# A change to a kernel

A Trainium2 kernel in raw Bass. Each change is traced through the code before it is run; then its result is given, and at the end why.

## The inputs

The reference program's inputs, by name, type and shape:

~~~text
L0_attn_x: float32 [8, 512, 128]
L0_attn_Wq: float32 [128, 128]
L0_attn_bq: float32 [128]
L0_attn_Wk: float32 [128, 128]
L0_attn_bk: float32 [128]
L0_attn_Wv: float32 [128, 128]
L0_attn_bv: float32 [128]
L0_attn_Wo: float32 [128, 128]
L0_attn_bo: float32 [128]
L0_ffn_g1: float32 [128]
L0_ffn_be1: float32 [128]
L0_ffn_mix_w: float32 [128, 128]
L0_ffn_mix_b: float32 [128]
L0_ffn_g2: float32 [128]
L0_ffn_be2: float32 [128]
L0_ffn_router_w: float32 [128, 8]
L0_ffn_w1: float32 [8, 128, 512]
L0_ffn_b1: float32 [8, 512]
L0_ffn_w2: float32 [8, 512, 128]
L0_ffn_b2: float32 [8, 128]
L0_c: float32 [8, 128]
L0_wmod: float32 [128, 768]
L1_attn_phase: float32 [4, 128]
L1_attn_Wq: float32 [128, 512]
L1_attn_bq: float32 [512]
L1_attn_Wk: float32 [128, 512]
L1_attn_bk: float32 [512]
L1_attn_Wv: float32 [128, 512]
L1_attn_bv: float32 [512]
L1_attn_Wo: float32 [512, 128]
L1_attn_bo: float32 [128]
L1_ffn_Wqkv: float32 [6, 128, 3072]
L1_ffn_q_scale: float32 [6, 64]
L1_ffn_k_scale: float32 [6, 64]
L1_ffn_Wo: float32 [6, 1024, 128]
L1_ffn_ln_g: float32 [6, 128]
L1_ffn_ln_b: float32 [6, 128]
L1_ffn_W1: float32 [6, 128, 682]
L1_ffn_b1: float32 [6, 682]
L1_ffn_W2: float32 [6, 341, 128]
L1_ffn_b2: float32 [6, 128]
L1_c: float32 [8, 128]
L1_wmod: float32 [128, 768]
~~~

## The kernel

This version passes the check below. Parts that the changes do not touch are left out, as marked.

~~~python
from contextlib import ExitStack
import numpy as np
import concourse.bass as bass
from concourse import mybir
F32 = mybir.dt.float32
BF16 = mybir.dt.bfloat16
ACT = mybir.ActivationFunctionType
ALU = mybir.AluOpType
AX_X = mybir.AxisListType.X
B, T, D = 8, 512, 128
P = 128
TT = T // P
EPS = 1e-5
BANK = 512
NEG = -1e30
H0, HD0 = 16, 8
E0, F0 = 8, 512
H1, HD1, TB = 4, 128, 32
DEPTH, H2, HD2, WIN = 6, 16, 64, 32
INNER = H2 * HD2
QK_SCALE = 8.0
DI = 341
PADW = WIN + 1
XW = PADW + T
LN_RANGE = 2.0 ** 20
def constants():
    f = np.float32
    c = {}
    c["ident"] = np.eye(P, dtype=f)
    c["mean"] = np.full((P, P), 1.0 / P, f)
    c["center"] = (np.eye(P) - 1.0 / P).astype(f)
    half = HD0 // 2
    inv = (1.0 / f(10000.0) ** (np.arange(0, HD0, 2, dtype=f) / f(HD0))).astype(f)
    ang = (np.arange(T, dtype=f)[:, None] * inv[None, :]).astype(f)
    d = np.arange(P) % HD0
    c["cos0"] = np.cos(ang).astype(f).T[d % half].copy()
    c["sin0"] = (np.sin(ang).astype(f).T[d % half] * np.where(d < half, -1, 1)[:, None]).astype(f)
    other = np.arange(P) + np.where(d < half, half, -half)
# ... lines 39 to 50 stand in the diff
    q = (np.arange(P) % WIN)[:, None]
    k = np.arange(2 * WIN)[None, :]
    ok = (q <= k) & (q >= k - WIN)
    first = ok & ((np.arange(P)[:, None] >= 64) | (k >= WIN))
    c["mask2"] = np.concatenate([np.where(ok, 0, NEG), np.where(first, 0, NEG)], 1).astype(f)
    hf = np.arange(0, HD2, 2, dtype=f)
    inv = (1.0 / f(10000.0) ** (hf / f(HD2))).astype(f)
    tok = np.arange(T, dtype=f)
    ang = (tok[:, None] * inv[None, :]).astype(f)
    ang = np.concatenate([ang, ang], 1)
    base = ((hf + f(0.4 * HD2)) / f(1.4 * HD2)).astype(f)
    power = ((tok - T // 2) / f(WIN // 2)).astype(f)
    scale = (base[None, :] ** power[:, None]).astype(f)
    scale = np.concatenate([scale, scale], 1)
    sign = np.where(np.arange(HD2) < HD2 // 2, -1, 1).astype(f)
    cos, sin = np.cos(ang).astype(f), (np.sin(ang) * sign).astype(f)
    co = np.stack([cos * scale, cos / scale], 1).reshape(TT, P, 2, HD2).transpose(1, 0, 2, 3)
    si = np.stack([sin * scale, sin / scale], 1).reshape(TT, P, 2, HD2).transpose(1, 0, 2, 3)
    c["cos2"] = np.ascontiguousarray(co.reshape(P, -1)).astype(f)
    c["sin2"] = np.ascontiguousarray(si.reshape(P, -1)).astype(f)
    return c
def column(v):
    return v.rearrange("(p one) -> p one", one=1)
def across(v, n=P):
    return v.partition_broadcast(n)
class Core:
    def __init__(self, nc, ctx):
        self.nc, self.ctx = nc, ctx
    def sb(self, ctx, name, shape, dt=F32):
        return ctx.enter_context(self.nc.sbuf_tensor(name, shape, dt))
    def ps(self, ctx, name, shape, dt=F32):
        return ctx.enter_context(self.nc.psum_tensor(name, shape, dt))
    def sem(self, name):
        return self.ctx.enter_context(self.nc.semaphore(name))
def prelude(core, A, C):
    nc = core.nc
    loaded, small, cast = core.sem("x_loaded"), core.sem("small_loaded"), core.sem("pick_loaded")
    turned, taken = core.sem("x_turned"), core.sem("x_taken")
    silu_ready, silu_turned, silu_t_ready = core.sem("silu_ready"), core.sem("silu_turned"), core.sem("silu_t_ready")
    mod_done, gate_step = core.sem("mod_done"), core.sem("gate_step")
    w_turned, w_taken = core.sem("w_turned"), core.sem("w_taken")
    bias_turned = core.sem("bias_turned")
    S = core
    with ExitStack() as ctx:
        xt = core.sb(ctx, "x_tokens", [P, B * TT, P])
        cc = core.sb(ctx, "cond", [B, 2, P])
        sc = core.sb(ctx, "cond_silu", [B, 2, P])
        sct = core.sb(ctx, "cond_silu_t", [P, 2, B])
        wmod = core.sb(ctx, "wmod", [P, 2, 6 * P])
        w4 = core.sb(ctx, "w_l0", [P, 4, P])
        sg = core.sb(ctx, "gate_sign", [P, 2 * B])
        ab = core.sb(ctx, "gate_size", [P, 2 * B])
        ra = core.sb(ctx, "gate_raw", [P, 2 * B])
        px = core.ps(ctx, "px", [P, 4, BANK])
# ... lines 105 to 111 stand in the diff
                for g in range(4):
                    sp.dma_start(xt[:, 8 * g:8 * g + 8, :],
                                 A["L0_attn_x"].rearrange("b t d -> (b t) d")[1024 * g:1024 * g + 1024, :]
                                 .rearrange("(n p) d -> p n d", p=P)).then_inc(loaded, 16)
                for n, ap in (("L0_attn_bk", S.bq[:, 1:2]), ("L0_attn_bq", S.bq[:, 0:1]), ("L0_attn_bo", S.bo0[:, :])):
                    sp.dma_start(ap, column(A[n])).then_inc(small, 16)
                sp.dma_start(S.bv0[:, :], across(A["L0_attn_bv"])).then_inc(small, 16)
                sp.wait_ge(loaded, 64)
                sp.wait_ge(small, 16 * NSMALL)
            @block.gpsimd
            def _(pool):
                pool.dma_start(S.pick[:, :, :].rearrange("p h m -> p (h m)"), C["pick"]).then_inc(cast, 16)
                pool.dma_start(S.identb[:, :], C["ident"]).then_inc(cast, 16)
                pool.memset(S.xa[:, :, 0:PADW], 0.0)
                pool.memset(S.xb[:, :, 0:PADW], 0.0)
                pool.wait_ge(cast, 32)
            @block.tensor
            def _(pe):
                pe.wait_ge(small, 16 * NSMALL)
                pe.wait_ge(silu_ready, 1)
                for l in range(2):
                    tr = pe.transpose(pm[:, 0, 8 * l:8 * l + 8], sc[:, l, :], S.ident[0:B, 0:B])
                tr.then_inc(silu_turned, 1)
                pe.transpose(pw[:, 0, 0:128], w4[:, 0, :], S.ident[:, :])
                pe.transpose(pw[:, 0, 128:256], w4[:, 1, :], S.ident[:, :])
                pe.transpose(pw[:, 0, 256:384], w4[:, 2, :], S.ident[:, :])
                pe.transpose(pw[:, 0, 384:512], w4[:, 3, :], S.ident[:, :]).then_inc(w_turned, 1)
                pe.matmul(pw[:, 1, 0:128], w4[:, 0, :], S.swap0[:, :], start=True, stop=True)
                pe.matmul(pw[:, 1, 128:256], w4[:, 1, :], S.swap0[:, :], start=True, stop=True)
                pe.matmul(pw[:, 1, 256:258], S.swap0[:, :], S.bq[:, 0:2], start=True, stop=True).then_inc(w_turned, 1)
                pe.wait_ge(silu_t_ready, 1)
                for l in range(2):
                    for j in range(6):
                        at = (l * 6 + j) * B
                        mm = pe.matmul(pm[:, 1, at:at + B], wmod[:, l, P * j:P * j + P], sct[:, l, :],
                                       start=True, stop=True)
                mm.then_inc(mod_done, 1)
                pe.wait_ge(loaded, 64)
                for n in range(B * TT // 4):
                    if n >= 4:
                        pe.wait_ge(taken, n - 3)
                    for c in range(4):
                        tr = pe.transpose(px[:, n % 4, P * c:P * c + P], xt[:, 4 * n + c, :], S.ident[:, :])
                    tr.then_inc(turned, 1)
# ... lines 156 to 162 stand in the diff
                    act.dma_start(wmod[:, l, :], A[f"L{l}_wmod"]).then_inc(small, 16)
                for i, n in enumerate(names):
                    act.dma_start(w4[:, i, :], A[n]).then_inc(small, 16)
                act.wait_ge(small, 16 * NSMALL)
                act.activation(sc[:, :, :], cc[:, :, :], ACT.Silu).then_inc(silu_ready, 1)
                for n in range(B * TT // 4):
                    act.wait_ge(turned, n + 1)
                    act.activation(S.xr[:, n, :], px[:, n % 4, :], ACT.Identity).then_inc(taken, 1)
            @block.vector
            def _(dve):
                dve.wait_ge(silu_turned, 1)
                dve.tensor_copy(sct[:, :, :].rearrange("p l b -> p (l b)"), pm[:, 0, 0:2 * B]).then_inc(silu_t_ready, 1)
                dve.wait_ge(w_turned, 1)
                dve.tensor_copy(S.w0[:, 0:4, :].rearrange("p n m -> p (n m)"), pw[:, 0, :])
                dve.wait_ge(w_turned, 2)
                dve.tensor_copy(S.w0[:, 4:6, :].rearrange("p n m -> p (n m)"), pw[:, 1, 0:256])
                dve.tensor_copy(S.bq[:, 2:4], pw[:, 1, 256:258])
                dve.wait_ge(mod_done, 1)
                m = pm[:, 1, 0:12 * B].rearrange("p (l j b) -> p l j b", l=2, j=6)
                for j in (0, 3):
                    dve.tensor_copy(S.mod[:, :, j, :], m[:, :, j, :])
                for j in (1, 4):
                    dve.tensor_scalar(S.mod[:, :, j, :], m[:, :, j, :], 1.0, None, ALU.add)
                n = 0
                for j in (2, 5):
                    raw = ra[:, :].rearrange("p (l b) -> p l b", l=2)
                    sgn, size = sg[:, :].rearrange("p (l b) -> p l b", l=2), ab[:, :].rearrange("p (l b) -> p l b", l=2)
                    for ins in (lambda: dve.tensor_scalar(sgn, m[:, :, j, :], 0.0, 2.0, ALU.is_ge, ALU.mult),
                                lambda: dve.tensor_scalar(sgn, sgn, 1.0, None, ALU.subtract),
                                lambda: dve.tensor_copy(raw, m[:, :, j, :]),
                                lambda: dve.scalar_tensor_tensor(out=size, in0=raw, scalar=-1.0, in1=raw, op0=ALU.mult, op1=ALU.max),
                                lambda: dve.tensor_scalar(size, size, 0.25, None, ALU.max),
                                lambda: dve.tensor_tensor(S.mod[:, :, j, :], sgn, size, ALU.mult)):
                        ins().then_inc(gate_step, 1)
                        n += 1
                        dve.wait_ge(gate_step, n)
def norm_stage(core, source, target, scale, shift, batches=B):
    nc, S = core.nc, core
    U = 4
    S.norms += 1
    tag = f"norm{S.norms}"
    centered, squared, var_done, ln_step, rstd_ready, scaled, done = S.norm_sems
    def stage(before):
        with ExitStack() as ctx:
            pc = core.ps(ctx, tag + "_pc", [P, U, BANK])
            pv = core.ps(ctx, tag + "_pv", [P, U, BANK])
            work = core.sb(ctx, tag + "_work", [P, U, T])
            with nc.Block() as block:
                @block.tensor
                def _(pe):
                    for r in range(batches // U):
                        for u in range(U):
                            b = U * r + u
                            if b >= U:
# ... lines 217 to 241 left out
                def _(dve):
                    for b in range(batches):
                        u = b % U
                        dve.wait_ge(rstd_ready, before + b + 1)
                        dve.tensor_tensor(work[:, u, :], pc[:, u, :], work[:, u, :], ALU.mult).then_inc(scaled, 1)
                        dve.wait_ge(scaled, before + b + 1)
                        dve.tensor_scalar(target(b), work[:, u, :], scale(b), shift(b), ALU.mult, ALU.add).then_inc(done, 1)
    return stage
def attention0(core):
    nc, S = core.nc, core
    names = ("proj_done rope_step q_ready parts_step v_done v_ready rep_done rep_taken score_done max_ready maxt_done "
             "part_step rows_ready gated st_done exp_done pv_done o_ready ot_done onorm_step of_done of_ready y_done "
             "x_ready hs_ready zeroed sel_ready").split()
    sm = {n: core.sem("a0_" + n) for n in names}
    NS = H0 * TT
    NE = NS // 2
    GH = 4
    NP = 3
    KR = NP * NP * HD0
    MR = 96
    KM = MR + NP
    with ExitStack() as ctx:
        hs = core.sb(ctx, "a0_hs", [P, T])
        ta, tb = core.sb(ctx, "a0_ta", [P, 2, T]), core.sb(ctx, "a0_tb", [P, 2, T])
        qk = core.sb(ctx, "a0_qk", [P, 2, T])
        rest = core.sb(ctx, "a0_rest", [P, 2, T])
        parts = core.sb(ctx, "a0_parts", [P, NP, 2, T], BF16)
        sel = core.sb(ctx, "a0_sel", [P, 2, NP, H0, KR], BF16)
        qs = core.sb(ctx, "a0_stacked", [P, 2, H0, T], BF16)
        vv = core.sb(ctx, "a0_v", [P, TT, H0, 32])
        mx = core.sb(ctx, "a0_max", [P, TT, H0])
        rem = core.sb(ctx, "a0_rem", [H0, 2, T])
        mid = core.sb(ctx, "a0_mid", [H0, T], BF16)
        mb = core.sb(ctx, "a0_maxparts", [96, T], BF16)
        pt = core.sb(ctx, "a0_probs", [P, 4, T])
        os_ = core.sb(ctx, "a0_o", [P, 2, T])
        rc = core.sb(ctx, "a0_rsum", [P, TT, GH])
        on = core.sb(ctx, "a0_onorm", [P, TT, P])
        of = core.sb(ctx, "a0_of", [P, T])
        tx = core.sb(ctx, "a0_tx", [P, T])
        ring = core.ps(ctx, "a0_ring", [P, 4, BANK])
        og = core.ps(ctx, "a0_og", [P, 2, BANK])
        t1 = core.ps(ctx, "a0_t1", [P, BANK])
        t2 = core.ps(ctx, "a0_t2", [P, BANK])
        with nc.Block() as block:
            def sequences(eng, one):
                with eng.Fori(0, B - 1) as b:
                    one(b, False)
                one(B - 1, True)
            def head_of(n):
                return n // (GH * TT), n // GH % TT, n % GH
            @block.gpsimd
            def _(pool):
                pool.memset(vv[:, :, :, :].rearrange("p c h m -> p (c h m)"), 0.0).then_inc(sm["zeroed"], 1)
# ... lines 296 to 305 stand in the diff
                    pool.tensor_copy(hs[:, :], S.h[:, b + 1, :]).then_inc(sm["hs_ready"], 1)
            @block.sync
            def _(sp):
                def rows(b, last):
                    sp.wait_ge(sm["part_step"], b * 6 + 6)
                    for i in range(NP):
                        sp.dma_start(qs[MR + i:MR + i + 1, 0, :, :],
                                     mb[32 * i:32 * i + H0, :]).then_inc(sm["rows_ready"], 16)
                sequences(sp, rows)
            @block.tensor
            def _(pe):
                def project(b, i):
                    if i == 0:
                        pe.wait_ge(sm["hs_ready"], b + 1)
                    else:
                        pe.wait_ge(sm["rope_step"], b * 4 + i)
                    pe.matmul(t2[:, :], S.w0[:, (0, 4, 1, 5)[i], :], hs[:, :], start=True, stop=True).then_inc(sm["proj_done"], 1)
                def one(b, last):
                    pe.wait_ge(sm["onorm_step"], b * 8 + 1)
                    for c in range(TT):
                        mm = pe.matmul(t1[:, P * c:P * c + P], hs[:, P * c:P * c + P], S.w0[:, 2, :], start=True, stop=True)
                    mm.then_inc(sm["v_done"], 1)
                    def stack(h):
                        if h == 0:
                            pe.wait_ge(sm["parts_step"], b * 4 + 4)
                            pe.wait_ge(sm["o_ready"], b * 4 + 1)
                        else:
                            pe.wait_ge(sm["rep_taken"], b * H0 + h)
                        for x in range(2):
                            for i in range(NP):
                                mm = pe.matmul(og[0:KR, x, :], sel[:, x, i, h, :], parts[:, i, x, :], start=(i == 0),
                                               stop=(i == NP - 1))
                        mm.then_inc(sm["rep_done"], 1)
                    def largest(h):
                        pe.wait_ge(sm["rep_taken"], b * H0 + h + 1)
                        for c in range(TT):
                            n = h * TT + c
                            if n >= 4 and n % 2 == 0:
                                pe.wait_ge(sm["max_ready"], b * NE + (n - 4) // 2 + 1)
                            pe.matmul(ring[:, n % 4, :], qs[0:KR, 0, h, P * c:P * c + P], qs[0:KR, 1, h, :], start=True,
                                      stop=True).then_inc(sm["score_done"], 1)
                    pe.wait_ge(sm["exp_done"], b * NE + 1)
                    for h in range(H0 + 1):
                        if h < H0:
                            stack(h)
                        if h:
                            largest(h - 1)
                    pe.wait_ge(sm["max_ready"], b * NE + NE)
                    pe.wait_ge(sm["x_ready"], b + 1)
                    for c in range(TT):
                        tr = pe.transpose(t2[0:H0, P * c:P * c + P], mx[:, c, :], S.ident[:, :])
                    tr.then_inc(sm["maxt_done"], 1)
                    pe.wait_ge(sm["rows_ready"], b * 16 * NP + 16 * NP)
                    def scores(n):
                        g, c, j = head_of(n)
                        if n >= 4 and n % 2 == 0:
                            pe.wait_ge(sm["exp_done"], b * NE + (n - 4) // 2 + 2)
                        pe.matmul(ring[:, n % 4, :], qs[0:KM, 1, GH * g + j, P * c:P * c + P], qs[0:KM, 0, GH * g + j, :],
                                  start=True, stop=True).then_inc(sm["st_done"], 1)
                    def weighted(n):
                        g, c, j = head_of(n)
                        pe.wait_ge(sm["exp_done"], b * NE + n // 2 + 2)
                        if n == 0:
                            pe.wait_ge(sm["v_ready"], b + 1)
                        if g >= 2 and n % (GH * TT) == 0:
                            pe.wait_ge(sm["o_ready"], b * 4 + g)
                        pe.matmul(og[32 * j:32 * j + 32, g % 2, :], vv[:, c, GH * g + j, :], pt[:, n % 4, :], start=(c == 0),
                                  stop=(c == TT - 1)).then_inc(sm["pv_done"], 1)
                    def turn_out(g):
                        pe.wait_ge(sm["o_ready"], b * 4 + g + 2)
                        if g:
                            pe.wait_ge(sm["onorm_step"], b * 8 + 2 * g + 1)
                        for c in range(TT):
                            tr = pe.transpose(t1[:, P * c:P * c + P], os_[:, g % 2, P * c:P * c + P], S.ident[:, :])
                        tr.then_inc(sm["ot_done"], 1)
                    LAG = 4
                    for n in range(NS + LAG):
                        if n < NS:
                            scores(n)
                        if n >= LAG:
                            weighted(n - LAG)
                        if n % (GH * TT) == 8 and n > GH * TT:
                            turn_out(n // (GH * TT) - 1)
                        if not last and n in (5, 9, 13, 17):
                            project(b + 1, n // 4 - 1)
                    turn_out(3)
                    pe.wait_ge(sm["onorm_step"], b * 8 + 9)
                    if not last:
                        pe.wait_ge(sm["rope_step"], b * 4 + 8)
                    for c in range(TT):
                        tr = pe.transpose(t2[:, P * c:P * c + P], on[:, c, :], S.ident[:, :])
                    tr.then_inc(sm["of_done"], 1)
                    pe.wait_ge(sm["of_ready"], b + 1)
# ... lines 399 to 406 stand in the diff
                def one(b, last):
                    def copy_out(g):
                        act.wait_ge(sm["pv_done"], b * NS + GH * TT * (g + 1))
                        if g >= 2:
                            act.wait_ge(sm["ot_done"], b * 4 + g - 1)
                        act.activation(os_[:, g % 2, :], og[:, g % 2, :], ACT.Identity).then_inc(sm["o_ready"], 1)
                    for h in range(H0):
                        act.wait_ge(sm["rep_done"], b * H0 + h + 1)
                        act.activation(qs[0:KR, :, h, :], og[0:KR, :, :], ACT.Identity).then_inc(sm["rep_taken"], 1)
                    for m in range(NE):
                        act.wait_ge(sm["st_done"], b * NS + 2 * m + 2)
                        if m >= 2:
                            act.wait_ge(sm["pv_done"], b * NS + 2 * m - 2)
                        s = 2 * m % 4
                        act.activation(pt[:, s:s + 2, :], ring[:, s:s + 2, :], ACT.Exp,
                                       scale=float(HD0) ** -0.5).then_inc(sm["exp_done"], 1)
                        if m % 8 == 3 and m > 8:
                            copy_out(m // 8 - 1)
                    copy_out(3)
                    act.wait_ge(sm["of_done"], b + 1)
                    act.activation(of[:, :], t2[:, :], ACT.Identity).then_inc(sm["of_ready"], 1)
# ... lines 428 to 434 stand in the diff
                def prepare(b):
                    for i in range(2):
                        for half, (table, out) in enumerate(((S.cos0, ta), (S.sin0, tb))):
                            dve.wait_ge(sm["proj_done"], b * 4 + 2 * i + half + 1)
                            at = 2 * half + i
                            dve.scalar_tensor_tensor(out=out[:, i, :], in0=t2[:, :], scalar=S.bq[:, at:at + 1], in1=table[:, :],
                                                     op0=ALU.add, op1=ALU.mult).then_inc(sm["rope_step"], 1)
                    dve.wait_ge(sm["rope_step"], b * 4 + 4)
                    dve.tensor_tensor(qk[:, :, :], ta[:, :, :], tb[:, :, :], ALU.add).then_inc(sm["q_ready"], 1)
                    dve.wait_ge(sm["q_ready"], b + 1)
                    dve.tensor_copy(parts[:, 0, :, :], qk[:, :, :]).then_inc(sm["parts_step"], 1)
                    dve.wait_ge(sm["parts_step"], b * 4 + 1)
                    dve.tensor_tensor(rest[:, :, :], qk[:, :, :], parts[:, 0, :, :], ALU.subtract).then_inc(sm["parts_step"], 1)
                    dve.wait_ge(sm["parts_step"], b * 4 + 2)
                    dve.tensor_copy(parts[:, 1, :, :], rest[:, :, :]).then_inc(sm["parts_step"], 1)
                    dve.wait_ge(sm["parts_step"], b * 4 + 3)
                    dve.tensor_tensor(parts[:, 2, :, :], rest[:, :, :], parts[:, 1, :, :], ALU.subtract).then_inc(sm["parts_step"], 1)
                def one(b, last):
                    dve.wait_ge(sm["v_done"], b + 1)
                    dve.tensor_tensor(vv[:, :, :, 0:HD0], t1[:, :].rearrange("p (c h d) -> p c h d", c=TT, h=H0),
                                      S.bv0[:, :].rearrange("p (h d) -> p h d", h=H0).unsqueeze(1).broadcast_to([P, TT, H0, HD0]),
                                      ALU.add).then_inc(sm["v_ready"], 1)
                    for m in range(NE):
                        h, c = m // 2, m % 2 * 2
                        dve.wait_ge(sm["score_done"], b * NS + 2 * m + 2)
                        dve.tensor_reduce(mx[:, c:c + 2, h], ring[:, 2 * m % 4:2 * m % 4 + 2, :], AX_X, ALU.max,
                                          negate=True).then_inc(sm["max_ready"], 1)
                    dve.wait_ge(sm["maxt_done"], b + 1)
                    k = b * 6
                    dve.tensor_copy(mb[0:H0, :], t2[0:H0, :]).then_inc(sm["part_step"], 1)
                    dve.wait_ge(sm["part_step"], k + 1)
                    dve.tensor_tensor(rem[:, 0, :], t2[0:H0, :], mb[0:H0, :], ALU.subtract).then_inc(sm["part_step"], 1)
                    dve.wait_ge(sm["part_step"], k + 2)
                    dve.tensor_copy(mid[:, :], rem[:, 0, :]).then_inc(sm["part_step"], 1)
                    dve.wait_ge(sm["part_step"], k + 3)
                    dve.tensor_copy(mb[32:32 + H0, :], mid[:, :]).then_inc(sm["part_step"], 1)
                    dve.tensor_tensor(rem[:, 1, :], rem[:, 0, :], mid[:, :], ALU.subtract).then_inc(sm["part_step"], 1)
                    dve.wait_ge(sm["part_step"], k + 5)
                    dve.tensor_copy(mb[64:64 + H0, :], rem[:, 1, :]).then_inc(sm["part_step"], 1)
                    if not last:
                        prepare(b + 1)
                    for g in range(4):
                        dve.wait_ge(sm["ot_done"], b * 4 + g + 1)
                        t = t1[:, :].rearrange("p (c j m) -> p c j m", c=TT, j=GH)
                        dve.reciprocal(rc[:, :, :], t[:, :, :, HD0]).then_inc(sm["onorm_step"], 1)
                        dve.wait_ge(sm["onorm_step"], b * 8 + 2 * g + 2)
                        o = on[:, :, GH * HD0 * g:GH * HD0 * (g + 1)].rearrange("p c (j d) -> p c j d", j=GH)
                        dve.tensor_tensor(o, t[:, :, :, 0:HD0], rc[:, :, :].unsqueeze(3).broadcast_to([P, TT, GH, HD0]),
                                          ALU.mult).then_inc(sm["onorm_step"], 1)
                    dve.wait_ge(sm["y_done"], b + 1)
                    dve.tensor_scalar(tx[:, :], t2[:, :], S.bo0[:, 0:1], S.mod[:, 0, 2, bass.ds(b, 1)], ALU.add,
                                      ALU.mult).then_inc(sm["gated"], 1)
                    dve.wait_ge(sm["gated"], b + 1)
                    dve.tensor_tensor(S.xr[:, b, :], S.xr[:, b, :], tx[:, :], ALU.add).then_inc(sm["x_ready"], 1)
                dve.sem_inc(sm["onorm_step"], 1)
                dve.sem_inc(sm["x_ready"], 1)
                dve.memset(sel[:, :, :, :, :].rearrange("p x i h m -> p (x i h m)"), 0.0).then_inc(sm["sel_ready"], 1)
                dve.wait_ge(sm["sel_ready"], 1)
                heads = S.identb[:, :].rearrange("p (h d) -> p h d", h=H0).unsqueeze(2).broadcast_to([P, H0, NP, HD0])
                for i in range(NP):
                    for x in range(2):
# ... lines 496 to 502 stand in the diff
    nc, S = core.nc, core
    loaded, mixed, step, done = core.sem("mix_loaded"), core.sem("mix_done"), core.sem("mix_step"), core.sem("mix_added")
    with ExitStack() as ctx:
        w = core.sb(ctx, "mix_w", [P, P])
        bias = core.sb(ctx, "mix_b", [P, 1])
        tmp = core.sb(ctx, "mix_tmp", [P, 4, T])
        pm = core.ps(ctx, "mix_ps", [P, 4, BANK])
        with nc.Block() as block:
            @block.sync
            def _(sp):
                sp.dma_start(w[:, :], A["L0_ffn_mix_w"]).then_inc(loaded, 16)
                sp.dma_start(bias[:, :], column(A["L0_ffn_mix_b"])).then_inc(loaded, 16)
            @block.tensor
            def _(pe):
                pe.wait_ge(loaded, 32)
                for b in range(B):
                    if b >= 4:
                        pe.wait_ge(step, b - 3)
                    pe.matmul(pm[:, b % 4, :], w[:, :], S.xa[:, b, PADW:], start=True, stop=True).then_inc(mixed, 1)
            @block.vector
            def _(dve):
                dve.wait_ge(loaded, 32)
                for b in range(B):
                    dve.wait_ge(mixed, b + 1)
                    dve.scalar_tensor_tensor(out=tmp[:, b % 4, :], in0=pm[:, b % 4, :], scalar=bias[:, 0:1],
                                             in1=S.xa[:, b, PADW:], op0=ALU.add, op1=ALU.add).then_inc(step, 1)
                    dve.wait_ge(step, b + 1)
                    dve.tensor_tensor(S.h[:, b, :], S.h[:, b, :], tmp[:, b % 4, :], ALU.add).then_inc(done, 1)
def router_stage(core, A, comb, b1t, b2t):
    nc, S = core.nc, core
    loaded = core.sem("rt_loaded")
    logits, biases, step = core.sem("rt_logits"), core.sem("rt_biases"), core.sem("rt_step")
    exp_done, turned, taken = core.sem("rt_exp"), core.sem("rt_turned"), core.sem("rt_taken")
    zeroed = core.sem("rt_zeroed")
    N = B * TT
    with ExitStack() as ctx:
        w = core.sb(ctx, "rt_w", [P, E0])
        b1 = core.sb(ctx, "rt_b1", [4 * E0, P])
        b2 = core.sb(ctx, "rt_b2", [E0, P])
        low = core.sb(ctx, "rt_lower", [P, E0 * E0])
        pr = core.sb(ctx, "rt_probs", [P, N, E0])
        mx, sm = core.sb(ctx, "rt_max", [P, N]), core.sb(ctx, "rt_sum", [P, N])
        gt, eq = core.sb(ctx, "rt_gt", [P, N, E0 * E0]), core.sb(ctx, "rt_eq", [P, N, E0 * E0])
        rank = core.sb(ctx, "rt_rank", [P, N, E0])
        part = core.sb(ctx, "rt_part", [P, 2, N, E0], BF16)
        parts = core.sb(ctx, "rt_parts", [P, N, 96])
        pl = core.ps(ctx, "rt_pl", [P, BANK])
        pb = core.ps(ctx, "rt_pb", [P, BANK])
        pt = core.ps(ctx, "rt_pt", [P, 4, BANK])
        with nc.Block() as block:
            @block.sync
            def _(sp):
                sp.dma_start(w[:, :], A["L0_ffn_router_w"]).then_inc(loaded, 16)
# ... lines 556 to 559 left out
            def _(pe):
                pe.wait_ge(loaded, 64)
                for n in range(N):
                    b, c = n // TT, n % TT
                    mm = pe.matmul(pl[:, E0 * n:E0 * n + E0], S.xa[:, b, PADW + P * c:PADW + P * c + P], w[:, :],
# ... lines 565 to 584 left out
            def _(pool):
                pool.memset(parts[:, :, :], 0.0).then_inc(zeroed, 1)
            @block.vector
            def _(dve):
# ... lines 589 to 594 left out
                lg = pl[:, 0:N * E0].rearrange("p (n e) -> p n e", e=E0)
                def wide(ap):
                    return ap[:, :].unsqueeze(2).broadcast_to([P, N, E0])
                def pairs(ap):
                    return ap[:, :, :].rearrange("p n (e o) -> p n e o", e=E0)
                def by_expert():
                    return pr[:, :, :].unsqueeze(3).broadcast_to([P, N, E0, E0])
                def by_other():
                    return pr[:, :, :].unsqueeze(2).broadcast_to([P, N, E0, E0])
# ... lines 604 to 613 left out
                ordered(dve.tensor_tensor(eq[:, :, :], eq[:, :, :], low[:, :].unsqueeze(1).broadcast_to([P, N, E0 * E0]),
# ... lines 615 to 619 left out
                dve.wait_ge(zeroed, 1)
                ordered(dve.tensor_copy(part[:, 0, :, :], pr[:, :, :]))
                ordered(dve.tensor_copy(parts[:, :, 0:E0], part[:, 0, :, :]))
                ordered(dve.tensor_tensor(pr[:, :, :], pr[:, :, :], part[:, 0, :, :], ALU.subtract))
                ordered(dve.tensor_copy(part[:, 1, :, :], pr[:, :, :]))
                ordered(dve.tensor_copy(parts[:, :, 32:32 + E0], part[:, 1, :, :]))
                ordered(dve.tensor_tensor(pr[:, :, :], pr[:, :, :], part[:, 1, :, :], ALU.subtract))
                ordered(dve.tensor_copy(parts[:, :, 64:64 + E0], pr[:, :, :]))
# ... lines 628 to 630 left out
def experts_stage(core, comb, w1, w2, b1t, b2t):
    nc, S = core.nc, core
    FC = F0 // P
    NH = E0 * FC
    sm = {n: core.sem("ex_" + n) for n in "h_done h_ready y_done c_done c_ready y_ready acc_ready x_ready".split()}
    with ExitStack() as ctx:
# ... lines 637 to 641 left out
        py = core.ps(ctx, "ex_py", [P, 2, BANK])
        pc = core.ps(ctx, "ex_pc", [P, 2, BANK])
        with nc.Block() as block:
            @block.tensor
            def _(pe):
                pe.wait_ge(S.experts_loaded, 32)
                with pe.Fori(0, B) as b:
                    def up(e):
# ... lines 650 to 654 left out
                        pe.wait_ge(sm["c_ready"], b * E0 + e + 1)
                        pe.matmul(pc[:, e % 2, :], S.pick[0:96, e, :], comb[:, b, :], start=True,
                                  stop=True).then_inc(sm["c_done"], 1)
                    def down(e):
                        pe.wait_ge(sm["y_ready"], b * E0 + e + 1)
# ... lines 660 to 665 left out
                    for e in range(E0 + 1):
                        if e < E0:
# ... lines 668 to 671 left out
            def _(act):
# ... lines 673 to 675 left out
                with act.Fori(0, B) as b:
                    for e in range(E0):
                        act.wait_ge(sm["y_done"], b * E0 + e + 1)
# ... lines 679 to 683 left out
                        act.wait_ge(sm["c_done"], b * E0 + e + 1)
                        act.wait_ge(sm["y_ready"], b * E0 + e + 1)
                        act.activation(cs[:, e % 2, :], pc[:, e % 2, :], ACT.Identity).then_inc(sm["c_ready"], 1)
            @block.vector
            def _(dve):
# ... lines 689 to 691 left out
                with dve.Fori(0, B) as b:
                    for e in range(E0):
                        dve.wait_ge(sm["y_done"], b * E0 + e + 3)
                        dve.wait_ge(sm["c_ready"], b * E0 + e + 3)
                        dve.wait_ge(sm["acc_ready"], b * E0 + e + 1)
                        dve.scalar_tensor_tensor(out=ys[:, e % 2, :], in0=py[:, e % 2, :], scalar=b2t[:, e:e + 1],
                                                 in1=cs[:, e % 2, :], op0=ALU.add, op1=ALU.mult).then_inc(sm["y_ready"], 1)
                    dve.wait_ge(sm["acc_ready"], b * E0 + E0 + 2)
# ... lines 700 to 702 left out
            def _(pool):
                pool.sem_inc(sm["acc_ready"], 2)
                with pool.Fori(0, B) as b:
                    pool.wait_ge(sm["x_ready"], b + 1)
                    for e in range(E0):
                        pool.wait_ge(sm["y_ready"], b * E0 + e + 3)
                        if e:
                            pool.wait_ge(sm["acc_ready"], b * E0 + e + 2)
                        pool.tensor_tensor(acc[:, :], acc[:, :] if e else S.h[:, b, :], ys[:, e % 2, :],
                                           ALU.add).then_inc(sm["acc_ready"], 1)
def ffn0(core, A, C, upto):
    nc, S = core.nc, core
    with ExitStack() as ctx:
        w1 = core.sb(ctx, "moe_w1", [P, E0, F0])
        w2 = core.sb(ctx, "moe_w2", [P, E0, F0 // P, P])
# ... lines 718 to 720 left out
        S.experts_loaded, gains = core.sem("experts_loaded"), core.sem("gains_loaded")
# ... lines 722 to 738 left out
def attention1(core, A, C):
    nc, S = core.nc, core
    sm = {n: core.sem("a1_" + n) for n in ("loaded loaded_cast trig_step trig_ready sin_done hs_ready proj_done act_ready dve_ready s_done v_done "
                                           "max_ready sub_ready exp_done sum_ready rsum_ready norm_ready t_done t_ready "
                                           "v_ready o_done o_ready y_done gated x_ready start setup").split()}
# ... lines 744 to 746 left out
    TWO_PI = 2 * np.pi
    TP_HI = float(np.float32(6.28125))
    TP_LO = float(TWO_PI - 6.28125)
    MAGIC = 1.5 * 2.0 ** 23
    with ExitStack() as ctx:
# ... lines 752 to 776 left out
        py = core.ps(ctx, "a1_py", [P, BANK])
        with nc.Block() as block:
# ... lines 779 to 900 left out
            def _(dve):
# ... lines 902 to 916 left out
                for part in range(2):
# ... lines 918 to 925 left out
                    if part == 0:
                        ordered(dve.tensor_scalar(red[:, part, :], red[:, part, :], float(np.pi / 2), None, ALU.add))
# ... lines 928 to 981 left out
        self.sm = {n: core.sem("la_" + n) for n in self.NAMES}
        self.xs_ready = [core.sem("la_xs%d_ready" % i) for i in range(TT)]
        sb = lambda name, shape, dt=F32: core.sb(ctx, "la_" + name, shape, dt)
# ... lines 985 to 1006 left out
        nc, S, sm = self.core.nc, self.core, self.sm
# ... lines 1008 to 1031 left out
        nc, S, sm = self.core.nc, self.core, self.sm
# ... lines 1033 to 1368 left out
    nc, S, sm = core.nc, core, F.sm
# ... lines 1370 to 1374 left out
        py = core.ps(ctx, "ff_py", [P, 2, BANK])
# ... lines 1376 to 1425 left out
        self.sm = {n: core.sem("ff_" + n) for n in "gate_done a_done gelu_ready h_ready y_done x_ready shifted".split()}
        sb = lambda name, shape: core.sb(ctx, "ff_" + name, shape)
# ... lines 1428 to 1433 left out
    nc, S = core.nc, core
# ... lines 1435 to 1444 left out
    nc, S = core.nc, core
    S.weights_a, S.weights_f = core.sem("weights_a"), core.sem("weights_f")
# ... lines 1447 to 1458 left out
            sp.dma_start(F.w2[0:DI - 2 * P, 2, :], A["L1_ffn_W2"][l][2 * P:DI, :]).then_inc(S.weights_f, 16)
            for c in range(2):
                sp.dma_start(F.b1[:, 3 * c:3 * c + 2], A["L1_ffn_b1"][l][DI * c:DI * c + 2 * P].rearrange("(a p) -> p a", p=P)).then_inc(S.weights_f, 16)
                sp.dma_start(F.b1[0:DI - 2 * P, 3 * c + 2:3 * c + 3], column(A["L1_ffn_b1"][l][DI * c + 2 * P:DI * c + DI])).then_inc(S.weights_f, 16)
            for ap, n in ((F.b2[:, 0:1], "b2"), (F.lnp[:, 0:1], "ln_g"), (F.lnp[:, 1:2], "ln_b")):
                sp.dma_start(ap, column(A["L1_ffn_" + n][l])).then_inc(S.weights_f, 16)
        norm_stage(S, lambda b: S.xr[:, b, :], lambda b: S.xa[:, b, PADW:],
                   lambda b: S.mod[:, 1, 4, b:b + 1], lambda b: S.mod[:, 1, 3, b:b + 1])(5 * B)
        L.setup(A, C)
        norm = norm_stage(core, lambda b: S.h[:, b, :], lambda b: S.h[:, b, :], lambda b: F.lnp[:, 0:1], lambda b: F.lnp[:, 1:2])
        with nc.Block() as block:
            @block.sync
            def _(sp):
                load_attention(sp, 0)
            @block.vector
            def _(dve):
                for n, k in (("gelu_ready", 3), ("h_ready", 3), ("x_ready", 2), ("y_done", 2)):
                    dve.sem_inc(F.sm[n], k)
        with nc.Fori(0, DEPTH) as layer:
            with nc.Block() as block:
                @block.sync
                def _(sp):
                    with nc.allow_non_contiguous_dma("small vectors turned onto the partitions"):
                        load_feedforward(sp, layer)
            L.layer(layer, 64 * layer + 64, S.xa, S.xb, A)
            with nc.Block() as block:
                @block.sync
                def _(sp):
                    sp.wait_ge(S.weights_f, 160 * layer + 160)
                    load_attention(sp, (layer + 1) % DEPTH)
            shift_stage(core, F, layer, S.xb)
            norm((layer + 6) * B)
            ffn_layer(core, F, layer, S.xb, S.xa)
        with nc.Block() as block:
            @block.sync
            def _(sp):
                sp.wait_ge(S.weights_a, 64 * DEPTH + 64)
            @block.vector
            def _(dve):
                for b in range(B):
                    dve.scalar_tensor_tensor(out=S.xr[:, b, :], in0=S.xa[:, b, PADW:], scalar=S.mod[:, 1, 5, b:b + 1],
                                             in1=S.xr[:, b, :], op0=ALU.mult, op1=ALU.add)
def program(nc, A, C, out, upto=99):
    with ExitStack() as ctx:
        nc.disable_value_cache = True
        S = Core(nc, ctx)
        S.xr = S.sb(ctx, "xr", [P, B, T])
        S.h = S.sb(ctx, "h", [P, B, T])
        S.xa = S.sb(ctx, "xa", [P, B, XW])
        S.xb = S.sb(ctx, "xb", [P, B, XW])
        S.ident, S.mean, S.center = (S.sb(ctx, n, [P, P]) for n in ("ident", "mean", "center"))
        S.identb = S.sb(ctx, "identb", [P, P], BF16)
        S.mod = S.sb(ctx, "mod", [P, 2, 6, B])
        S.eps = S.sb(ctx, "eps", [P, 1])
# ... lines 1513 to 1520 stand in the diff
        S.w0 = S.sb(l0, "w0", [P, 6, P])
        S.norms = 0
        S.norm_sems = [S.sem("norm_" + n) for n in ("centered", "squared", "var", "ln", "rstd", "scaled", "done")]
        S.constants_set = S.sem("constants_set")
        with nc.Block() as block:
            @block.vector
            def _(dve):
                dve.memset(S.eps[:, :], EPS).then_inc(S.constants_set, 1)
                dve.memset(S.half_range[:, :], float(0.5 * np.log(LN_RANGE))).then_inc(S.constants_set, 1)
                dve.wait_ge(S.constants_set, 2)
        prelude(S, A, C)
        if upto >= 1:
            norm_stage(S, lambda b: S.xr[:, b, :], lambda b: S.h[:, b, :],
                       lambda b: S.mod[:, 0, 1, b:b + 1], lambda b: S.mod[:, 0, 0, b:b + 1])(0)
        if upto >= 2:
            attention0(S)
        if upto >= 3:
            ffn0(S, A, C, upto)
        l0.close()
        if upto >= 5:
            norm_stage(S, lambda b: S.xr[:, b, :], lambda b: S.h[:, b, :],
                       lambda b: S.mod[:, 1, 1, b:b + 1], lambda b: S.mod[:, 1, 0, b:b + 1])(4 * B)
        if upto >= 6:
            attention1(S, A, C)
        if upto >= 7:
            local_layers(S, A, C, upto)
        store(S, out, S.h if upto in (1, 3, 5) else S.xr)
def store(core, out, src):
    nc, S = core.nc, core
    turned, taken, stored = core.sem("out_turned"), core.sem("out_taken"), core.sem("out_stored")
    with ExitStack() as ctx:
        px = core.ps(ctx, "out_px", [P, 4, BANK])
        xt = core.sb(ctx, "out_tokens", [P, B, T])
        with nc.Block() as block:
            @block.tensor
            def _(pe):
                for n in range(B):
                    if n >= 4:
                        pe.wait_ge(taken, n - 3)
                    for c in range(TT):
                        tr = pe.transpose(px[:, n % 4, P * c:P * c + P], src[:, n, P * c:P * c + P], S.ident[:, :])
                    tr.then_inc(turned, 1)
            @block.scalar
            def _(act):
                for n in range(B):
                    act.wait_ge(turned, n + 1)
                    act.activation(xt[:, n, :], px[:, n % 4, :], ACT.Identity).then_inc(taken, 1)
            @block.sync
            def _(sp):
                for n in range(B):
                    sp.wait_ge(taken, n + 1)
                    sp.dma_start(out[n].rearrange("(c p) d -> p c d", p=P),
                                 xt[:, n, :].rearrange("p (c d) -> p c d", c=TT)).then_inc(stored, 16)
# ... lines 1574 to 1580 left out
def kernel(**inputs):
# ... lines 1582 to 1585 left out
    for name in INPUTS:
        a = np.ascontiguousarray(inputs[name])
        arrays[f"in_{name}"] = a
        args[name] = nc.dram_tensor(f"in_{name}", a.shape, mybir.dt.from_np(a.dtype), kind="ExternalInput").ap()
    for name, a in constants().items():
        a = np.ascontiguousarray(a)
# ... lines 1592 to 1597 left out
~~~

## The check

Each version is built for the chip and then run in the instruction-level simulator with its race detector on. The run must end, and the outputs must be finite and agree with the reference within bounds. A version can fail by a data race, a semaphore race, a deadlock, NaN or inf, wrong values, a read of memory that it has not written, or a refusal by the build. The simulator fills memory that was never written with NaN and refuses most reads of bytes that still belong to an earlier tile.

## Change 1, to the kernel above

~~~diff
--- before.py
+++ after.py
@@ -39,12 +39,11 @@
     swap = np.zeros((P, P), f)
     swap[other, np.arange(P)] = 1
     c["swap0"] = swap
-    c["headmask0"] = (np.arange(P)[:, None] // HD0 == np.arange(H0)[None, :]).astype(f)
-    pick = np.zeros((P, H0, P), f)
+    pick = np.zeros((P, E0, P), f)
     for part in range(3):
-        for h in range(H0):
+        for h in range(E0):
             pick[32 * part + h, h, :] = 1
-    c["pick"] = pick.reshape(P, H0 * P)
+    c["pick"] = pick.reshape(P, E0 * P)
     c["lower"] = np.broadcast_to(np.tril(np.ones((E0, E0), f), -1).reshape(1, -1), (P, E0 * E0)).copy()
     t = np.arange(P) % TB
     c["mask1"] = np.where(t[:, None] == t[None, :], 0, NEG).astype(f)
@@ -105,7 +104,7 @@
         pm = core.ps(ctx, "pm", [P, 2, BANK])
         pw = core.ps(ctx, "pw", [P, 2, BANK])
         names = ["L0_attn_Wq", "L0_attn_Wk", "L0_attn_Wv", "L0_attn_Wo"]
-        NSMALL = 7 + 2 + 2 + 4 + 4
+        NSMALL = 6 + 2 + 2 + 4 + 4
         with nc.Block() as block:
             @block.sync
             def _(sp):
@@ -156,7 +155,7 @@
             @block.scalar
             def _(act):
                 for n, ap in (("ident", S.ident), ("mean", S.mean), ("center", S.center), ("cos0", S.cos0),
-                              ("sin0", S.sin0), ("swap0", S.swap0), ("headmask0", S.headmask0)):
+                              ("sin0", S.sin0), ("swap0", S.swap0)):
                     act.dma_start(ap[:, :], C[n]).then_inc(small, 16)
                 for l in range(2):
                     act.dma_start(cc[:, l, :], A[f"L{l}_c"]).then_inc(small, 16)
@@ -296,10 +295,6 @@
                 pool.wait_ge(sm["zeroed"], 1)
                 pool.memset(vv[:, :, :, HD0:HD0 + 1], 1.0).then_inc(sm["zeroed"], 1)
                 pool.wait_ge(sm["zeroed"], 2)
-                pool.memset(qs[64:P, :, :, :].rearrange("p x h t -> p (x h t)"), 0.0).then_inc(sm["zeroed"], 1)
-                pool.wait_ge(sm["zeroed"], 3)
-                pool.memset(qs[MR:KM, 1, :, :].rearrange("p h t -> p (h t)"), 1.0).then_inc(sm["zeroed"], 1)
-                pool.wait_ge(sm["zeroed"], 4)
                 pool.tensor_copy(hs[:, :], S.h[:, 0, :]).then_inc(sm["hs_ready"], 1)
                 with pool.Fori(0, B - 1) as b:
                     pool.wait_ge(sm["v_done"], b + 1)
@@ -399,8 +394,7 @@
                     pe.matmul(t2[:, :], S.w0[:, 3, :], of[:, :], start=True, stop=True).then_inc(sm["y_done"], 1)
                 for i in range(4):
                     project(0, i)
-                pe.wait_ge(sm["zeroed"], 4)
-                pe.wait_ge(sm["sel_ready"], 7)
+                pe.wait_ge(sm["sel_ready"], 9)
                 sequences(pe, one)
             @block.scalar
             def _(act):
@@ -428,7 +422,7 @@
                 act.preload_act_table_set("natural_log_exp_and_others")
                 act.sem_inc(sm["exp_done"], 1)
                 act.sem_inc(sm["o_ready"], 1)
-                act.wait_ge(sm["zeroed"], 4)
+                act.wait_ge(sm["sel_ready"], 9)
                 sequences(act, one)
             @block.vector
             def _(dve):
@@ -496,7 +490,10 @@
                         block_rows = sel[:, x, i, :, :].rearrange("p h (a c d) -> p h a c d", a=NP, c=NP)
                         rows = block_rows[:, :, i, :, :] if x == 0 else block_rows[:, :, :, i, :]
                         dve.tensor_copy(rows, heads).then_inc(sm["sel_ready"], 1)
+                dve.memset(qs[64:P, :, :, :].rearrange("p x h t -> p (x h t)"), 0.0).then_inc(sm["sel_ready"], 1)
                 prepare(0)
+                dve.wait_ge(sm["sel_ready"], 8)
+                dve.memset(qs[MR:KM, 1, :, :].rearrange("p h t -> p (h t)"), 1.0).then_inc(sm["sel_ready"], 1)
                 dve.wait_ge(sm["zeroed"], 2)
                 sequences(dve, one)
 def mix_stage(core, A):
@@ -1513,8 +1510,8 @@
         S.half_range = S.sb(ctx, "half_range", [P, 1])
         l0 = ctx.enter_context(ExitStack())
         S.cos0, S.sin0 = (S.sb(l0, n, [P, T]) for n in ("cos0", "sin0"))
-        S.swap0, S.headmask0 = S.sb(l0, "swap0", [P, P]), S.sb(l0, "headmask0", [P, H0])
-        S.pick = S.sb(l0, "pick", [P, H0, P], BF16)
+        S.swap0 = S.sb(l0, "swap0", [P, P])
+        S.pick = S.sb(l0, "pick", [P, E0, P], BF16)
         S.bq = S.sb(l0, "bq", [P, 4])
         S.bo0 = S.sb(l0, "bo0", [P, 1])
         S.bv0 = S.sb(l0, "bv0", [P, P])
~~~

### Trace

1. The diff, in order.
 - `constants()`: `headmask0` goes. `pick` shrinks from [128, 16, 128] to [128, 8, 128].
 - `prelude`: `NSMALL` 7+2+2+4+4 becomes 6+2+2+4+4, and the ACT list of loads loses `headmask0`.
 - `attention0`, pool: two memsets on `qs` (rows 64:128, then rows 96:99 of index 1) and the waits on `zeroed` 3 and 4 go.
 - `attention0`, PE: `zeroed` 4 goes, `sel_ready` 7 becomes 9.
 - `attention0`, ACT: `zeroed` 4 becomes `sel_ready` 9.
 - `attention0`, DVE: both memsets appear, around `prepare(0)`, with a wait on `sel_ready` 8.
 - `program`: `S.headmask0` goes and `S.pick` becomes [P, E0, P] BF16.

2. Does a smaller `pick` change any value read? The printed reader is `S.pick[0:96, e, :]` in the experts, with `e` from 0 to 7. For e = 7 the old table has ones in rows 7, 39 and 71, and the new loop sets `pick[32 * part + 7, 7, :]`, the same rows. Slices 8 to 15 are gone, and no printed line indexes them; `attention0` selects through `sel`, built from `identb`. The DRAM constant is [128, 1024] and the destination `p h m -> p (h m)` is 8*128 = 1024 wide. It is still issued by `pool.dma_start`, which the Trainium skill (DMA: Bandwidth & Descriptors) requires for a cast to bf16. Shapes and values agree.

3. Does `headmask0` have a reader left? None of the printed lines of prelude, `attention0` or the experts names it. Only its load and allocation did. Left-out lines cannot be checked, and nothing points to a use there.

4. Does the count on `small` still match? ACT issues `ident`, `mean`, `center`, `cos0`, `sin0`, `swap0` = 6, then 2 of `cc`, 2 of `wmod`, 4 of `w4`: 14. SP issues 3 columns and `bv0`: 4. The total is 18, and `NSMALL` is 6+2+2+4+4 = 18, so the wait is for 288, exactly all loads. No partial sum can satisfy it, and none is missing.

5. What values does `sel_ready` take? DVE runs `memset(sel)` giving 1 and waits for it. Six `tensor_copy(rows, heads)` give 2 to 7. `memset(qs[64:P])` gives 8. After `prepare(0)` comes `wait_ge(sel_ready, 8)`, then `memset(qs[MR:KM, 1])` gives 9. At the wait for 8 only eight increments have been issued, so 8 means all of them, the first `qs` memset included. The 9th is issued after that wait. All nine come from one engine, and the waits of PE and ACT are for the full total. No other increment can meet them.

6. Are the two overlapping memsets ordered? Rows 96:99 of index 1 get 0.0 first and 1.0 second. The Trainium skill (VectorE: DVE Perf Modes) warns that a DRAIN is not a visibility fence on the same engine. Here the wait for 8 stands between them, so the ones land over the zeros.

7. Can moving the second memset behind `prepare(0)` deadlock? `prepare(0)` waits on `proj_done` 1, 2, 3, 4. PE runs `project(0, 0)` after `hs_ready` 1, then `project(0, i)` after `rope_step` i, before its wait on `sel_ready` 9. Pool gives `hs_ready` 1 after `zeroed` 2, both its own memsets. So the alternation is project 0, rope 1, project 1, rope 2, project 2, rope 3, project 3, rope 4; then q and parts steps wait only on DVE increments. DVE reaches the memset and gives 9. `project` needs no ACT step. ACT waits for 9 after its own `sem_inc` lines, and nobody in this prefix needs ACT. No cycle.

8. Who touches `qs` rows 64:128 afterwards, and is each behind the memsets?
 - ACT: `qs[0:KR, :, h, :]` with KR = 3*3*8 = 72 overlaps rows 64 to 71. Its first write follows `sel_ready` 9, so the zeros cannot overwrite head data.
 - SP: `qs[MR + i, 0, :, :]`, rows 96, 97, 98 of index 0, has no wait of its own on `sel_ready`. For b = 0 it waits `part_step` 6. DVE gives those increments inside `one(0)`, after its own wait on `sel_ready` 8, so the zero memset is complete before them. The ones memset covers index 1 only and is disjoint from index 0. This order is closed by the wait for 8.
 - PE: `largest` reads 0:72, and `scores` reads 0:99 of both indices. PE waited for 9; rows 72:96 are zeros, rows 96:99 are ones in index 1 and the DMA rows in index 0, behind `rows_ready` 48.
 For b = 3 and the last b = 7 nothing rewrites the constant rows; ACT stays in 0:72 and SP in index 0. They persist as before.

9. PE loses its wait on `zeroed` 4. Was anything else behind it? Pool zeroes all of `vv` and sets the ones column 8, `zeroed` 1 and 2. `weighted(0)` reads `vv[:, c, h, :]` behind `v_ready` 1. DVE issues the add that gives `v_ready` only after `dve.wait_ge(sm["zeroed"], 2)`, still present before `sequences`. The order runs pool, DVE, PE. ACT does not touch `vv`. Later iterations write only `0:HD0`. Closed by transit through DVE.

10. Are the new operands legal on DVE? The first starts at partition 64 with 64 partitions and is a contiguous 2*16*512 = 16384 bf16 run; the second starts at 96 with 3 partitions, 8192 elements. Both are in SBUF. Neither has tensor inputs, so the two-input quadrant hang condition on the same VectorE page cannot apply with them as A. The neighbour `prepare(0)` writes `ta`, `tb`, `qk`, `rest`, `parts`, none of which is `qs`.

11. Pool neighbours: after `zeroed` 2 comes `tensor_copy(hs, S.h[:, 0, :])`, now earlier. `S.h` was finished in the norm stage's block, and no removed wait guarded `hs`. The next reader, `project(0, 0)`, waits `hs_ready` 1. Space only shrinks: 2 KiB per partition for `pick` and 64 bytes for the mask.

12. Weighing. No count, order or shape failed. The riskiest new access is SP's DMA into rows 96:99 against DVE's zero memset, since SP has no direct wait on it; `dve.wait_ge(sm["sel_ready"], 8)`, ahead of the `part_step` increments, closes it. The likely outcome is a pass, with the small remainder on a left-out use of the removed names.

Verdict before the run: it passes the check (chance of passing: 94 in 100).

### Result

The version passed the check.

## Why change 1 passed

A near version deadlocked:

~~~text
DeadlockException: Deadlock detected!
simulate(): machine quiescent with 26 timeline(s) still parked — deadlock:
  core 0 I-167: parked on SemWait { wait: SyncWait { sync_type: semaphore, id: 109, ant_name: Some("small_loaded"), wait_mode: sem_ge_imm, wait_value: Some(304), wait_reg: None }, receive_overhead_ns: 8 }
  core 0 I-187: parked on SemWait { wait: SyncWait { sync_type: semaphore, id: 114, ant_name: Some("silu_turned"), wait_mode: sem_ge_imm, wait_value: Some(1), wait_reg: None }, receive_overhead_ns: 7 }
[cut]
~~~

From that version to this one:

~~~diff
--- before.py
+++ after.py
@@ -105,5 +105,5 @@
         pw = core.ps(ctx, "pw", [P, 2, BANK])
         names = ["L0_attn_Wq", "L0_attn_Wk", "L0_attn_Wv", "L0_attn_Wo"]
-        NSMALL = 7 + 2 + 2 + 4 + 4
+        NSMALL = 6 + 2 + 2 + 4 + 4
         with nc.Block() as block:
             @block.sync
~~~

The change removes one load on `small`, so the constant must fall with it. ACT issues six named tables, 2 loads of `cc`, 2 of `wmod` and 4 of `w4`: 14. SP adds 4. That is 18 loads, or 288, and `NSMALL = 6 + 2 + 2 + 4 + 4` asks for exactly 16 * 18.

The near version kept 7. Its message shows a wait on `small_loaded` for 304 = 16 * 19, which 18 loads never reach. ACT waits on `small` before the Silu, and PE before its first transpose, so `silu_turned` stays at 0 and the DVE wait for 1 is parked too. The rule comes from the code: a wait must not exceed the sum of increments its semaphore can receive. The skill page adds that each DMA counts 16.

The moved memsets also hold. `dve.wait_ge(sm["sel_ready"], 8)` orders the zeros before the ones, and before the `part_step` increments that release the SP row DMA. PE and ACT wait for all nine increments. PE's four first projections stand ahead of its wait for 9, so `prepare(0)` can finish.

On a chip. No chip run of this version is shown, and a pass in the simulator leaves that open.

The trace in hindsight. The forecast was right. Step 4 decided it: 14 + 4 = 18 loads, a wait for 288, the very count that the near version missed at 304. Steps 5 to 8 close the moved memsets; their counts of 8 and 9, KR = 72 and the four-step hand-off with `proj_done` and `rope_step` hold on recount. Step 3 rested on left-out lines for the absence of another `headmask0` reader, and step 2 likewise for `pick` slices 8 to 15. The pass settles both for the simulated build. Step 11 also took the end of the norm stage's block as ordering `S.h`; the pass agrees, in the simulator only.

To carry over. When a change removes a DMA load, recount every load that increments the shared semaphore, over all issuing engines, and compare 16 times that count with each wait on it.
